# A change to a kernel

A Trainium2 kernel in raw Bass. Each change is traced through the code before it is run; then its result is given, and at the end why.

## The inputs

From the reference program:

~~~python
kernel_name = 'mk_decoder_postln_d1_seqx_r4_370b8a'
~~~

The reference program's inputs, by name, type and shape:

~~~text
x: float32 [2, 512, 1024]
ctx_4096: float32 [2, 1024, 1024]
L0_attn_w_q: float32 [1024, 4096]
L0_attn_w_k: float32 [1024, 1024]
L0_attn_w_v: float32 [1024, 1024]
L0_attn_w_o: float32 [4096, 1024]
L0_attn_w_lq: float32 [1024, 256]
L0_attn_w_lk: float32 [256, 4096]
L0_attn_w_lv: float32 [1024, 4096]
L0_attn_w_lo: float32 [4096, 1024]
L0_xattn_x1_scale: float32 [1]
L0_xattn_x1_zp: float32 [1]
L0_xattn_x2_scale: float32 [1]
L0_xattn_x2_zp: float32 [1]
L0_ffn_weight: float32 [1024, 1024]
~~~

## The kernel

This version passes the check below. Parts that the changes do not touch are left out, as marked.

~~~python
from contextlib import ExitStack
import numpy as np
import concourse.bass as bass
from concourse import mybir
ALU = mybir.AluOpType
ACT = mybir.ActivationFunctionType
F32 = mybir.dt.float32
F32R = mybir.dt.float32r
BF16 = mybir.dt.bfloat16
RMAX = bass.bass_isa.ReduceOp.max
P = 128
B, S, D = 2, 512, 1024
H, KVH, HD = 32, 8, 128
# ... lines 14 to 18 left out
TT = S // P
N = 512
# ... lines 21 to 27 left out
C_LK, C_KV, C_Q, C_LV, C_PREV, C_OWN, CHUNKS = 0, 2, 6, 14, 22, 30, 38
# ... lines 29 to 41 left out
UNITS = 8
# ... lines 43 to 73 left out
def scores_made(G, u, i, first=False):
# ... lines 75 to 89 left out
def unused(g, c):
    return isinstance(g, int) and g == 0 and C_PREV <= c < C_OWN
def chunk(b, g, c):
    return b * PER_BATCH + C_LQ + g * CHUNKS + c
def program(nc, wstream, xt, x, ctxt, wf, cos, sin, mask, ident, quant, out):
    ctx = ExitStack()
    with ctx:
        def sem(name):
            return ctx.enter_context(nc.semaphore(name))
# ... lines 99 to 122 left out
        with ExitStack() as mem:
# ... lines 124 to 132 left out
            o_hi, o_lo = (sb(n, [P, UNITS, S], F32R, mem) for n in ("o_hi", "o_lo"))
# ... lines 134 to 154 left out
        parked_0, parked = at(112, "parked_0", [P, D], F32), at(80, "parked", [P, TT - 1, D], F32)
        q2 = at(164, "q2", [P, KT, D], BF16)
        q1f, q1 = at(180, "q1f", [P, 2, D], F32), at(188, "q1", [P, 2, D], BF16)
        q1T_1 = at(192, "q1T_1", [P, 2, D], BF16)
        corr1 = at(196, "corr1", [P, D], F32)
        x_first = at(132, "x_first", [P, KT, S], F32)
        def tile(i):
            return xs[:, i] if i < TT else acc[:, i - TT]
        def product_of(t):
            return parked_0[:] if t == 0 else parked[:, t - 1]
        IS1, IS2, Z1, Z2, RZ1, RZ2, D1, D2, S12, KD, ND1, ND2 = range(12)
        XS, WS, INV, C1, C2, C3, EPS_AT, W_PART, W_RUN, W_ALL, X_PART, X_ALL, NRZ1 = range(12, 25)
        def col(c):
            return sc[:, c:c + 1]
        scratch = probs[:].rearrange("p a n -> p (a n)")
        rope_a = [scratch[:, 1024 * i:1024 * i + 512] for i in range(2)]
        rope_b = [scratch[:, 1024 * i + 512:1024 * i + 1024] for i in range(2)]
        v_raw = scratch[:, 2048:2560]
        def rope_at(i, late):
            return x_first[:, i - HG - 1] if late and i > HG else rope_a[i % 2]
        x_raw = [scratch[:, 1024 * i:1024 * (i + 1)] for i in range(2)]
        BANK_A = [ctx.enter_context(nc.psum_tensor(f"bank_a{i}", [P, N], F32)) for i in range(4)]
        BANK_B = [ctx.enter_context(nc.psum_tensor(f"bank_b{i}", [P, N], F32)) for i in range(4)]
        consts_in = sem("consts_in")
        x_in = [sem(f"x_in{i}") for i in range(2)]
        x_first_in = [sem(f"x_first_in{k}") for k in range(KT)]
        first_hi_done, first_lo_done = sem("first_hi_done"), sem("first_lo_done")
        x_hi_done = sem("x_hi_done")
        x_lo_done = sem("x_lo_done")
        acc_in = sem("acc_in")
        raw_in = [sem(f"raw_in{s}") for s in range(RAW)]
        hi_done = sem("hi_done")
        lo_done = sem("lo_done")
        chunk_used = sem("chunk_used")
        lq_ready, lq_hi_done, lq_lo_done = sem("lq_ready"), sem("lq_hi_done"), sem("lq_lo_done")
        lk_ready = sem("lk_ready")
        kv_ready = sem("kv_ready")
        q_ready = sem("q_ready")
        lv_ready = sem("lv_ready")
        rope_read = sem("rope_read")
        rope_sum = sem("rope_sum")
        rope_hi = sem("rope_hi")
        rope_lo = sem("rope_lo")
        v_copied = sem("v_copied")
        vT_ready, v_hi_done, v_lo_done = sem("vT_ready"), sem("v_hi_done"), sem("v_lo_done")
        lv_hi_done, lv_lo_done = sem("lv_hi_done"), sem("lv_lo_done")
        scores_ready = sem("scores_ready")
        scores_seen = sem("scores_seen")
        masked = sem("masked")
        exped = sem("exped")
        inverted = sem("inverted")
        normed = sem("normed")
# ... lines 207 to 212 stand in the diff
        added = sem("added")
        ln_stats, ln_moments = sem("ln_stats"), sem("ln_moments")
        ln_root, ln_inv, ln_done = sem("ln_root"), sem("ln_inv"), sem("ln_done")
        qv_in = sem("qv_in")
        stage_in = sem("stage_in")
        affine = sem("affine")
        piece_clipped = sem("piece_clipped")
        q2_done = sem("q2_done")
        q2_out = sem("q2_out")
        piece_turn = sem("piece_turn")
        wf_in = sem("wf_in")
        w_part_done, w_run_done = sem("w_part_done"), sem("w_run_done")
        w_scaled = sem("w_scaled")
        w_clipped, piece_hi_done, piece_lo_done = sem("w_clipped"), sem("piece_hi_done"), sem("piece_lo_done")
        wf_out, wf_hi_in, wf_lo_in = sem("wf_out"), sem("wf_hi_in"), sem("wf_lo_in")
        cols_added = sem("cols_added")
        q2_0_in = [sem(f"q2_0_in{h}") for h in range(2)]
        q2_in, xs_in = sem("q2_in"), sem("xs_in")
        r_out = sem("r_out")
        scalars = sem("scalars")
        tables = sem("tables")
        warm = sem("warm")
        dve_step = sem("dve_step")
        q1_shifted, q1_rounded, q1_done = sem("q1_shifted"), sem("q1_rounded"), sem("q1_done")
        q1T_ready, q1T_done = sem("q1T_ready"), sem("q1T_done")
        sums_scaled, sums_added, corr_added = sem("sums_scaled"), sem("sums_added"), sem("corr_added")
        colsum_ready, corr_done = sem("colsum_ready"), sem("corr_done")
        cross_ready, cross_summed = sem("cross_ready"), sem("cross_summed")
        r_stats = sem("r_stats")
        moments_ready, roots_ready = sem("moments_ready"), sem("roots_ready")
        shifts_ready = sem("shifts_ready")
        x2_done = sem("x2_done")
        x_max = sem("x_max")
        w_all, x_all = sem("w_all"), sem("x_all")
        x2T_ready = sem("x2T_ready")
        x2T_hi_done, x2T_lo_done = sem("x2T_hi_done"), sem("x2T_lo_done")
        ffn_ready, ffn_parked, ffn_read = sem("ffn_ready"), sem("ffn_parked"), sem("ffn_read")
        y_done, y_out = sem("y_done"), sem("y_out")
        def wait(eng, s, value):
            if not isinstance(value, int) or value > 0:
                eng.wait_ge(s, value)
        def bank_done(s, G, t, used):
            return (s, 3 * G + t + 1) if t < 3 else (chunk_used, used)
        def load_x(eng, b, quarter):
            if quarter >= 2:
                eng.wait_ge(x_lo_done, quarter - 1)
            eng.dma_start(x_raw[quarter % 2], xt[b, :, 1024 * quarter:1024 * (quarter + 1)])\
               .then_inc(x_in[quarter % 2], 16)
        def load_first(eng, kind, k):
            if kind == "x":
                eng.dma_start(x_first[:, k], xt[0, :, S * k:S * (k + 1)]).then_inc(x_first_in[k], 16)
# ... lines 264 to 268 left out
        def _(sp):
            def load(b, g, c, pos, n):
                slot = RAW_SLOT[pos]
# ... lines 272 to 283 left out
            def load_wf(b, g, j):
# ... lines 285 to 287 left out
                elif j or not isinstance(g, int) or g:
# ... lines 289 to 340 left out
            for c in range(CHUNKS):
                load(b, KVH - 1, c, c, chunk(b, 1, c))
                pieces(b, KVH - 1, c)
                if c == C_OWN:
# ... lines 345 to 376 left out
        def _(pool):
            def low(b, g, c, pos):
                if unused(g, c):
                    if c == C_PREV:
                        pool.wait_ge(lo_done, chunk(b, g, c))
                        pool.sem_inc(lo_done, C_OWN - C_PREV)
                    return
                pool.wait_ge(hi_done, chunk(b, g, c) + 1)
                r, s = RAW_SLOT[pos], SPLIT_SLOT[pos]
                nc.gpsimd.tensor_tensor(w_lo[:, s], w_raw[:, r], w_hi[:, s].bitcast(F32),
                                        ALU.subtract).then_inc(lo_done, 1)
# ... lines 388 to 391 left out
            def piece_low(m):
                pool.wait_ge(piece_hi_done, m + 1)
                nc.gpsimd.tensor_tensor(stage_w[:].bitcast(F32R), stage_w[:], piece_hi[:].bitcast(F32),
                                        ALU.subtract).then_inc(piece_lo_done, 1)
# ... lines 396 to 399 left out
            def behind_normalisation(G, c):
                if c < AHEAD:
                    pool.wait_ge(normed, 4 * (UNITS * (G - 1) + UNITS - 2 + c // 2 + 1))
                elif c > C_PREV + AHEAD:
                    pool.wait_ge(normed, 4 * (UNITS * G + (c - C_PREV - AHEAD) // 2 + 1))
            def group(b, g, first):
                G = g + KVH * b
                for c in range(CHUNKS):
                    if not first or (b == 0 and c >= C_OWN):
# ... lines 409 to 441 left out
        def _(act):
            def high(b, g, c, pos, n):
                r, s = RAW_SLOT[pos], SPLIT_SLOT[pos]
                if unused(g, c):
                    if c == C_PREV:
                        act.wait_ge(hi_done, chunk(b, g, c))
                        act.sem_inc(hi_done, C_OWN - C_PREV)
                    return
                steps = g - n[0]
                act.wait_ge(raw_in[r], 16 * (RAW_USE[n[1]] + steps * RAW_PER_GROUP[r]))
                if SPLIT_BACK[n[1]]:
                    act.wait_ge(chunk_used, chunk(b, g, c) - SPLIT_BACK[n[1]] + 1)
                nc.scalar.activation(w_hi[:, s], w_raw[:, r], ACT.Copy).then_inc(hi_done, 1)
            def high_ahead(b, g, c, table_g):
                c += AHEAD
                over = CHUNKS if table_g < KVH else C_TAIL
                if c < over:
                    high(b, g, c, c, (table_g, chunk(b, table_g, c)))
                elif table_g < KVH:
                    high(b, g + 1, c - CHUNKS, c - CHUNKS, (table_g + 1, chunk(b, table_g + 1, c - CHUNKS)))
                elif b + 1 < B:
                    c -= C_TAIL + C_LQ
                    high(b + 1, 0, c, LQ_POS + C_LQ + c, (0, chunk(b + 1, 0, c)))
            def split_x(b, quarter):
                if quarter == 0:
                    act.wait_ge(chunk_used, chunk(b - 1, KVH - 1, CHUNKS))
                    act.wait_ge(pT_ready, 3 * UNITS * KVH * b)
                    load_x(act, b, 0)
                    load_x(act, b, 1)
                elif quarter < 3:
                    load_x(act, b, quarter + 1)
                act.wait_ge(x_in[quarter % 2], 16 * (quarter // 2 + 1))
                nc.scalar.activation(xT_hi[:, 2 * quarter:2 * quarter + 2].rearrange("p k n -> p (k n)"),
                                     x_raw[quarter % 2], ACT.Copy).then_inc(x_hi_done, 1)
            def first_high(k):
                act.wait_ge(x_first_in[k], 16)
                nc.scalar.activation(xT_hi[:, k], x_first[:, k], ACT.Copy).then_inc(first_hi_done, 1)
            def rotated_high(G, i, hi, late=False):
                act.wait_ge(rope_sum, ROPES * G + i + 1)
                nc.scalar.activation(hi, rope_at(i, late), ACT.Copy).then_inc(rope_hi, 1)
            def exponentials(G, u, first, blocks=(0, 1, 2, 3)):
                before, latent = masked_before(G, u, first), not first and u % 4 >= 2
                for i in blocks:
                    qt, _, at, w = TRI[i]
                    part, low = probs[:, u % 2, at:at + w], row_min[:, u % 2, i:i + 1]
                    of = part
                    if latent and qt == 0:
                        of, low = first_scores[:, u % 2], first_min[:, u % 2:u % 2 + 1]
                    else:
                        act.wait_ge(masked, before + (min(i, 2) if latent else i) + 1)
                    nc.scalar.activation(part, of, ACT.Exp, bias=low, scale=-1.0,
                                         accum_out=row_sum[:, u % 2, i:i + 1]).then_inc(exped, 1)
            def pT_high(G, u, first):
                for i, (bank, at, w) in enumerate(pT_pieces(u, first)):
                    act.wait_ge(pT_ready, 3 * (UNITS * G + u) + i + 1)
                    nc.scalar.activation(pT_part(at, w)[0], BANK_B[bank][:, 0:w], ACT.Copy).then_inc(pT_hi_done, 1)
            def o_high(G, u, first):
                act.wait_ge(o_ready, UNITS * G + u + 1)
                w = N
                if not first and u % 4 < 2:
                    w = N - P
                    if u % 2 == 0:
                        nc.scalar.activation(last_out[:, 0], BANK_B[3][:, w:N], ACT.Copy)
                nc.scalar.activation(o_hi[:, u, 0:w], BANK_B[3][:, 0:w], ACT.Copy).then_inc(o_hi_done, 1)
            def last_high(G, j):
                act.wait_ge(last_summed, 2 * G + j + 1)
                nc.scalar.activation(o_hi[:, 4 * j:4 * j + 2, N - P:N], last_out[:], ACT.Copy).then_inc(last_hi_done, 1)
            def root_of_x1(b, t):
                n = TT * b + t
                act.wait_ge(ln_moments, n + 1)
                act.wait_ge(scalars, 1)
                nc.scalar.activation(spread[:, n:n + 1], moments[:, n, 1:2], ACT.Sqrt,
                                     bias=col(EPS_AT)).then_inc(ln_root, 1)
            def shift_piece(G, j):
                act.wait_ge(stage_in, 16 * (2 * G + j + 1))
                act.wait_ge(scalars, 1)
                nc.scalar.activation(stage[:], stage[:], ACT.Identity, bias=qv[:, 3:4],
                                     scale=col(IS2)).then_inc(affine, 1)
            def piece_high(m):
                act.wait_ge(w_clipped, m + 1)
                wait(act, wf_out, 32 * m)
                nc.scalar.activation(piece_hi[:], stage_w[:], ACT.Copy).then_inc(piece_hi_done, 1)
            def shift_x1(i):
                to = q1f_0 if i < TT else q1f
                act.wait_ge(ln_done, i + 1)
                if i >= TT:
                    act.wait_ge(chunk_used, B * PER_BATCH)
                if i % TT >= 2:
                    act.wait_ge(q1_done, i - 1)
                nc.scalar.activation(to[:, i % 2], acc[:, i % TT], ACT.Relu, bias=qv[:, 1:2],
                                     scale=col(IS1)).then_inc(q1_shifted, 1)
            def centre_q1(i):
                of = q1f_0 if i < TT else q1f
                to = q1_0[:, i] if i < TT else q1[:, i % 2]
                act.wait_ge(q1_rounded, i + 1)
                if i >= TT + 2:
                    act.wait_ge(q1T_ready, i - 1)
                nc.scalar.activation(to, of[:, i % 2], ACT.Identity, bias=col(NRZ1),
                                     accum_out=q1_sums[:, i:i + 1]).then_inc(q1_done, 1)
            def add_sums(i):
                act.wait_ge(q1_done, i + 1)
                nc.scalar.activation(q1_shift[:, i:i + 1], q1_sums[:, i:i + 1], ACT.Copy,
                                     scale=col(C3)).then_inc(sums_scaled, 1)
                act.wait_ge(sums_scaled, i + 1)
                nc.scalar.activation(acc[:, i % TT], acc[:, i % TT], ACT.Identity,
                                     bias=q1_shift[:, i:i + 1]).then_inc(sums_added, 1)
            def copy_q1T(i):
                act.wait_ge(q1T_ready, i + 1)
                bank = BANK_A[i] if i < TT else BANK_B[i % 2]
                to = q1T[:, i] if i < TT else q1T_1[:, i % 2]
                if i >= TT + 2:
                    act.wait_ge(cross_ready, 2 * TT + 2 * (i - TT - 1))
                nc.scalar.activation(to, bank[:].bitcast(BF16), ACT.Copy).then_inc(q1T_done, 1)
# ... lines 555 to 586 left out
            def group(b, g, tg):
# ... lines 588 to 590 left out
                def latent_values_high():
                    for t in range(TT):
                        act.wait_ge(*bank_done(lv_ready, G, t, chunk(b, g, C_PREV)))
                        bank = BANK_A if late else BANK_B
                        nc.scalar.activation(lv_hi[:, t], bank[t][:], ACT.Copy).then_inc(lv_hi_done, 1)
                for c in range(CHUNKS):
# ... lines 597 to 599 left out
                    if late and c == C_OWN - AHEAD:
# ... lines 601 to 610 left out
                    if c == 6:
                        act.wait_ge(chunk_used, chunk(b, g, C_Q))
                        nc.scalar.activation(v_raw, BANK_B[1][:], ACT.Copy).then_inc(v_copied, 1)
                    if c == 7:
                        rotated_high(G, 4, keys_hi[:, 0])
                    if c == 9:
                        act.wait_ge(vT_ready, G + 1)
                        nc.scalar.activation(v_hi[:].rearrange("p t n -> p (t n)"), BANK_B[2][:],
                                             ACT.Copy).then_inc(v_hi_done, 1)
# ... lines 620 to 655 left out
            for b in range(B):
# ... lines 657 to 668 left out
                for l in range(2):
                    act.wait_ge(*((chunk_used, chunk(b, 0, 0)) if l else (lq_ready, b + 1)))
                    nc.scalar.activation(lq_hi[:, l], BANK_B[l][:], ACT.Copy).then_inc(lq_hi_done, 1)
# ... lines 672 to 692 left out
            def x2T_high(i):
                for half in range(2):
                    act.wait_ge(x2T_ready, 2 * i + half + 1)
                    nc.scalar.activation(x2T_hi[i // TT][:, i % TT, N * half:N * (half + 1)],
                                         BANK_B[2 * (i % 2) + half][:], ACT.Copy).then_inc(x2T_hi_done, 1)
            def park(t):
                act.wait_ge(ffn_ready, 2 * t + 2)
                for half in range(2):
                    nc.scalar.activation(product_of(t)[:, N * half:N * (half + 1)],
                                         BANK_A[2 * (t % 2) + half][:], ACT.Copy).then_inc(ffn_parked, 1)
# ... lines 703 to 753 left out
            root(3, NT + 3)
            x2T_high(TT + 3)
            for i in range(TT, NT):
                root(i, NT + i)
        @block.vector
        def _(dve):
            def rotate(G, i, bank, ready, late):
                a, r = rope_at(i, late), rope_b[i % 2]
                if late and i > HG:
                    dve.wait_ge(rope_sum, ROPES * G + i - 1)
                elif i >= 2:
                    dve.wait_ge(rope_lo, ROPES * G + i - 1)
                dve.wait_ge(*ready)
                nc.vector.tensor_tensor(a, bank[:], cos_sb[:], ALU.mult)
                nc.vector.tensor_tensor(r[0:64], bank[64:128], sin_sb[64:128], ALU.mult)
                nc.vector.tensor_tensor(r[64:128], bank[0:64], sin_sb[0:64], ALU.mult).then_inc(rope_read, 1)
                dve.wait_ge(rope_read, ROPES * G + i + 1)
                nc.vector.tensor_tensor(a, a, r, ALU.add).then_inc(rope_sum, 1)
            def rotated_low(G, i, hi, lo, late=False):
                dve.wait_ge(rope_hi, ROPES * G + i + 1)
                nc.vector.tensor_tensor(lo, rope_at(i, late), hi.bitcast(F32), ALU.subtract).then_inc(rope_lo, 1)
            def mask_scores(G, u, first):
                def block(to, of, w, low):
                    nc.vector.tensor_tensor_reduce(
                        out=to, in0=of, in1=mask_sb[:, N - w:N], scale=-SCALE, scalar=3.4e38, op0=ALU.add,
                        op1=ALU.min, accum_out=low).then_inc(masked, 1)
                for i, (qt, bank, at, w) in enumerate(TRI):
                    if qt == 0 and not first and u % 4 >= 2:
                        continue
                    col = at - N * bank
                    if qt == 0:
                        col = PAIR_AT + P * (u % 2) if first else PAIR_AT
                    dve.wait_ge(scores_ready, scores_made(G, u, i, first))
                    if not first and u % 4 == 3 and bank == 2:
                        dve.wait_ge(last_made, 2 * G + u // 4 + 1)
                    dve.sem_inc(scores_seen, 1)
                    block(probs[:, u % 2, at:at + w], BANK_B[bank][:, col:col + w], w, row_min[:, u % 2, i:i + 1])
                if not first and u % 4 < 2:
                    block(first_scores[:, u % 2], BANK_B[2][:, PAIR_AT + P:PAIR_AT + 2 * P], P,
                          first_min[:, u % 2:u % 2 + 1])
            def normalise(G, u):
                dve.wait_ge(exped, 4 * (UNITS * G + u + 1))
                nc.vector.reciprocal(row_inv[:, u % 2], row_sum[:, u % 2]).then_inc(inverted, 1)
                dve.wait_ge(inverted, UNITS * G + u + 1)
                for i, (_, _, at, w) in enumerate(TRI):
                    part = probs[:, u % 2, at:at + w]
                    nc.vector.tensor_scalar(part, part, row_inv[:, u % 2, i:i + 1], None,
                                            ALU.mult).then_inc(normed, 1)
            def pT_low(G, u, first):
                for i, (bank, at, w) in enumerate(pT_pieces(u, first)):
                    hi, lo = pT_part(at, w)
                    dve.wait_ge(pT_hi_done, 3 * (UNITS * G + u) + i + 1)
                    nc.vector.tensor_tensor(lo, BANK_B[bank][:, 0:w], hi.bitcast(F32),
# ... lines 807 to 813 stand in the diff
                made = BANK_B[2][:, PAIR_AT:PAIR_AT + 2 * P]
                dve.wait_ge(o_hi_done, UNITS * G + 4 * j + 1)
                nc.vector.tensor_tensor(last_out[:, 0], made[:, 0:P], last_out[:, 0], ALU.add)
                nc.vector.tensor_copy(last_out[:, 1], made[:, P:2 * P]).then_inc(last_read, 1)
            def last_sum_of_second(G, j):
                dve.wait_ge(last_read, 2 * G + j + 1)
                nc.vector.tensor_tensor(last_out[:, 1], BANK_B[3][:, N - P:N], last_out[:, 1],
                                        ALU.add).then_inc(last_summed, 1)
            def last_low(G, j):
                dve.wait_ge(last_hi_done, 2 * G + j + 1)
                nc.vector.tensor_tensor(o_lo[:, 4 * j:4 * j + 2, N - P:N], last_out[:],
                                        o_hi[:, 4 * j:4 * j + 2, N - P:N].bitcast(F32),
                                        ALU.subtract).then_inc(last_lo_done, 1)
            def add_part(b, p, half, used, first):
                if first:
                    dve.wait_ge(acc_in, 16 * (b + 1 + (half if b else 0)))
                for t in range(TT):
                    dve.wait_ge(*bank_done(part_ready, p, t, used))
                    if not first:
                        dve.wait_ge(added, 4 * (p - 2) + t + 1)
                    where = acc[:, t, N * half:N * (half + 1)]
                    nc.vector.tensor_tensor(where, BANK_A[t][:], where, ALU.add).then_inc(added, 1)
            def quantise_piece(b, G, j):
                n = 2 * G + j
                dve.wait_ge(affine, n + 1)
                nc.vector.tensor_scalar(stage[:], stage[:], QMIN, QMAX, ALU.max, ALU.min).then_inc(piece_clipped, 1)
                dve.wait_ge(piece_clipped, n + 1)
                wait(dve, q2_out, 16 * n)
                dve.wait_ge(cols_added, n + b + 1)
                nc.vector.tensor_scalar(stage_q[:], stage[:], ROUND, col(RZ2), ALU.add,
                                        ALU.subtract).then_inc(q2_done, 1)
            def largest_weight(G, j):
                m = 2 * G + j
                dve.wait_ge(wf_in, 16 * (m + 1))
                wait(dve, w_run_done, m)
                nc.vector.tensor_reduce(col(W_PART), stage_w[:], mybir.AxisListType.X, ALU.max,
                                        apply_absolute_value=True).then_inc(w_part_done, 1)
                dve.wait_ge(w_part_done, m + 1)
                nc.vector.tensor_tensor(col(W_RUN), col(W_RUN), col(W_PART), ALU.max).then_inc(w_run_done, 1)
            def clip_weights(g, j):
                m = 2 * g + j
                dve.wait_ge(wf_in, 16 * (2 * KVH + m + 1))
                nc.vector.tensor_scalar(stage_w[:], stage_w[:], col(WS), FP8_MAX, ALU.mult, ALU.min).then_inc(w_scaled, 1)
                dve.wait_ge(w_scaled, m + 1)
                nc.vector.tensor_scalar(stage_w[:], stage_w[:], -FP8_MAX, None, ALU.max).then_inc(w_clipped, 1)
            def round_x1(i):
                at_i = (q1f_0 if i < TT else q1f)[:, i % 2]
                dve.wait_ge(q1_shifted, i + 1)
                nc.vector.tensor_scalar(at_i, at_i, QMAX, ROUND, ALU.min, ALU.add).then_inc(q1_rounded, 1)
            def cross_residual(t, half):
                n = TT * half + t
                dve.wait_ge(cross_ready, n + 1)
# ... lines 866 to 881 left out
            def layernorm_of_x1(b, t):
# ... lines 883 to 886 left out
                nc.vector.tensor_scalar(acc[:, t], acc[:, t], moments[:, n, 0:1], spread[:, n:n + 1],
                                        ALU.subtract, ALU.mult).then_inc(ln_done, 1)
# ... lines 889 to 898 left out
            def scalar_work():
# ... lines 900 to 905 left out
                for z, zc, rz, d, nd in ((z1, Z1, RZ1, D1, ND1), (z2, Z2, RZ2, D2, ND2)):
                    link(nc.vector.tensor_scalar(col(zc), z, QMIN, QMAX, ALU.max, ALU.min))
                    link(nc.vector.tensor_scalar(col(rz), col(zc), ROUND, None, ALU.add))
                    link(nc.vector.tensor_scalar(col(zc), col(rz), ROUND, None, ALU.subtract))
                    link(nc.vector.tensor_tensor(col(d), z, col(zc), ALU.subtract))
# ... lines 911 to 921 left out
            def group(b, g, first):
# ... lines 923 to 929 left out
                for i in range(ROPES):
# ... lines 931 to 937 left out
                    elif i not in (0, HG + 1):
                        rotated_low(G, i - 1, *tiles[i - 1][2:])
                    if i == HG:
# ... lines 941 to 944 left out
                        nc.vector.tensor_tensor(v_lo[:].rearrange("p t n -> p (t n)"), BANK_B[2][:],
                                                v_hi[:].bitcast(F32).rearrange("p t n -> p (t n)"),
                                                ALU.subtract).then_inc(v_lo_done, 1)
# ... lines 948 to 961 left out
                def latent_values_low():
                    for t in range(TT):
                        dve.wait_ge(lv_hi_done, TT * G + t + 1)
                        bank = BANK_A if late else BANK_B
                        nc.vector.tensor_tensor(lv_lo[:, t], bank[t][:], lv_hi[:, t].bitcast(F32),
                                                ALU.subtract).then_inc(lv_lo_done, 1)
# ... lines 968 to 1014 left out
            def x_low(b, quarter):
                dve.wait_ge(x_hi_done, quarter + 1)
                k = slice(2 * quarter, 2 * quarter + 2)
                nc.vector.tensor_tensor(xT_lo[:, k].rearrange("p k n -> p (k n)"), x_raw[quarter % 2],
                                        xT_hi[:, k].bitcast(F32).rearrange("p k n -> p (k n)"),
                                        ALU.subtract).then_inc(x_lo_done, 1)
# ... lines 1021 to 1029 left out
            def first_low(c):
                r, s = RAW_SLOT[LQ_POS + c], SPLIT_SLOT[LQ_POS + c]
                dve.wait_ge(hi_done, c + 1)
                nc.vector.tensor_tensor(w_lo[:, s], w_raw[:, r], w_hi[:, s].bitcast(F32),
                                        ALU.subtract).then_inc(lo_done, 1)
            nc.vector.memset(col_part[:, 0, 0:N // 2], 0.0).then_inc(warm, 1)
            for b in range(B):
                if b == 0:
                    for k in range(KT):
                        dve.wait_ge(first_hi_done, k + 1)
                        nc.vector.tensor_tensor(xT_lo[:, k], x_first[:, k], xT_hi[:, k].bitcast(F32),
                                                ALU.subtract).then_inc(first_lo_done, 1)
                        if k % 2:
                            first_low(k // 2)
                for l in range(2):
                    dve.wait_ge(lq_hi_done, 2 * b + l + 1)
                    nc.vector.tensor_tensor(lq_lo[:, l], BANK_B[l][:], lq_hi[:, l].bitcast(F32),
                                            ALU.subtract).then_inc(lq_lo_done, 1)
# ... lines 1048 to 1074 left out
            def layernorm(i, n, done):
                dve.wait_ge(roots_ready, n + 1)
                link(nc.vector.reciprocal(spread[:, i:i + 1], spread[:, i:i + 1]))
                nc.vector.tensor_scalar(tile(i), tile(i), moments[:, i, 0:1], spread[:, i:i + 1],
                                        ALU.subtract, ALU.mult).then_inc(done, 1)
# ... lines 1080 to 1088 left out
            def x2T_low(i):
                for half in range(2):
                    dve.wait_ge(x2T_hi_done, 2 * i + half + 1)
                    part = slice(N * half, N * (half + 1))
                    nc.vector.tensor_tensor(x2T_lo[i // TT][:, i % TT, part], BANK_B[2 * (i % 2) + half][:],
                                            x2T_hi[i // TT][:, i % TT, part].bitcast(F32),
                                            ALU.subtract).then_inc(x2T_lo_done, 1)
# ... lines 1096 to 1198 left out
            for half in range(2):
                where = tile(i)[:, N * half:N * (half + 1)]
                nc.vector.tensor_scalar(where, where, moments[:, i, 0:1], spread[:, i:i + 1],
                                        ALU.subtract, ALU.mult).then_inc(y_done, 1)
        @block.tensor
        def _(pe):
# ... lines 1205 to 1208 left out
            def weights(pos, a, z):
                s = SPLIT_SLOT[pos]
# ... lines 1211 to 1213 left out
            def scores(G, u, first, late):
# ... lines 1215 to 1220 left out
                elif u == 1:
# ... lines 1222 to 1225 left out
                for qt, bank, at, w in TRI:
# ... lines 1227 to 1232 left out
                    elif u == 0:
                        pe.wait_ge(lv_lo_done, TT * G + bank + 1)
                    if qt:
                        keys = keys_hi[:, of, 0:w], keys_lo[:, of, 0:w]
                        to = BANK_B[bank][:, col:col + w]
                    elif first:
                        keys = keys_hi[:, of, 0:P], keys_lo[:, of, 0:P]
                        to = BANK_B[bank][:, PAIR_AT + P * (u % 2):PAIR_AT + P * (u % 2) + P]
                    else:
                        keys = keys_hi[:, 0:h + 2:h + 1, 0:P], keys_lo[:, 0:h + 2:h + 1, 0:P]
                        to = BANK_B[bank][:, PAIR_AT:PAIR_AT + 2 * P].rearrange("p (a n) -> p a n", a=2)
                    last = product(to, q, keys, True, True)
                    if qt or u % 2 == 0 or not first:
                        last.then_inc(scores_ready, 1)
            def transposes(G, u, first):
                if u + 1 < UNITS:
                    pe.wait_ge(masked, masked_before(G, u + 2, first))
                else:
                    pe.wait_ge(pT_lo_done, 3 * (UNITS * G + u))
                pe.wait_ge(normed, 4 * (UNITS * G + u + 1))
                row = {qt: at for qt, _, at, _ in TRI}
                if not first and u % 4 == 2:
                    pe.wait_ge(last_read, 2 * G + u // 4 + 1)
                places = pT_places(u, first)
                for n, (kt, bank, col, _, _) in enumerate(places):
                    for qt in range(kt, TT):
                        src, dst = row[qt] + P * kt, col + P * (qt - kt)
                        last = nc.tensor.transpose(BANK_B[bank][:, dst:dst + P], probs[:, u % 2, src:src + P],
                                                   ident_sb[:])
                    if n + 1 == TT or places[n + 1][1] != bank:
                        last.then_inc(pT_ready, 1)
            def values(G, u, first, late):
                h, latent = unit(u, first)
                pe.wait_ge(pT_lo_done, 3 * (UNITS * G + u + 1))
                if u == (HG if late else 0):
                    pe.wait_ge(lv_lo_done, TT * G + TT)
                if u == 0:
                    pe.wait_ge(v_lo_done, G + 1)
                else:
                    pe.wait_ge(o_lo_done, UNITS * G + u)
                plain = not first and not latent
                if not first and u % 4 == 2:
                    pe.wait_ge(last_summed, 2 * G + u // 4 + 1)
                if plain and u % 2:
                    product(BANK_B[2][:, PAIR_AT:PAIR_AT + 2 * P], (v_hi[:, TT - 1], v_lo[:, TT - 1]),
                            pT_part(LAST + 256, 256), True, True).then_inc(last_made, 1)
                for kt, _, _, at, w in sorted(pT_places(u, first)):
                    if not latent:
                        v = v_hi[:, kt], v_lo[:, kt]
                    else:
                        v = lv_hi[:, kt, HD * h:HD * (h + 1)], lv_lo[:, kt, HD * h:HD * (h + 1)]
                    if plain and kt == TT - 1:
                        continue
                    last = product(BANK_B[3][:, P * kt:N], v, pT_part(at, w), kt == 0,
                                   kt == TT - (2 if plain else 1))
# ... lines 1288 to 1297 stand in the diff
                    last = product(BANK_A[t][:], o, weights(pos, 0, N), u == 0, u == 3)
                    if t == TT - 1:
                        last.then_inc(chunk_used, 1)
                    elif u == 3:
                        last.then_inc(part_ready, 1)
            def column_sums(b):
                pe.wait_ge(cols_added, (2 * KVH + 1) * (b + 1))
                for half in range(2):
                    nc.tensor.matmul(BANK_B[2 + half][:], ones[:], col_part[:, half], start=True,
                                     stop=True).then_inc(colsum_ready, 1)
            def transpose_q1(i):
                pe.wait_ge(q1_done, i + 1)
                bank = BANK_A[i] if i < TT else BANK_B[i % 2]
                of = q1_0[:, i] if i < TT else q1[:, i % 2]
                if i >= TT + 2:
                    pe.wait_ge(q1T_done, i - 1)
                for k in range(KT):
                    last = nc.tensor.transpose(bank[:].bitcast(BF16)[:, P * k:P * (k + 1)],
                                               of[:, P * k:P * (k + 1)], ident_b[:])
                last.then_inc(q1T_ready, 1)
            def early_cross(half, later):
                if not later:
                    pe.wait_ge(q2_0_in[half], 16)
                for k in range(4 * later, 4 * later + 4):
                    for t in range(TT):
                        if k == 0:
                            pe.wait_ge(*((cross_summed, t + 1) if half else (q1T_done, t + 1)))
                        last = nc.tensor.matmul(BANK_A[t][:], q1T[:, t, P * k:P * (k + 1)], q2_0[half][:, k],
                                                start=k == 0, stop=k == KT - 1)
                        if k == KT - 1:
                            last.then_inc(cross_ready, 1)
            def group(b, g, first):
                G = g + KVH * b
                p = 4 * KVH * b + 4 * g - 2
                for l in range(2):
                    split(b, g, C_LK + l)
                    if first:
                        pe.wait_ge(lq_lo_done, 2 * b + l + 1)
                    for h in range(HG):
                        if l == 0 and not first:
                            pe.wait_ge(added, 4 * (p - 1) + h + 1)
                        last = product(BANK_A[h][:], weights(C_LK + l, HD * h, HD * (h + 1)),
                                       (lq_hi[:, l], lq_lo[:, l]), l == 0, l == 1)
                        if h == HG - 1:
                            last.then_inc(chunk_used, 1)
                        elif l == 1:
                            last.then_inc(lk_ready, 1)
                if not first:
                    values(G - 1, UNITS - 1, False, False)
                if not (first and b == 0):
                    pe.wait_ge(pT_lo_done, 3 * UNITS * G)
                for c in range(4):
# ... lines 1350 to 1359 left out
                def queries(k, h):
# ... lines 1361 to 1364 left out
                    last = product(BANK_A[h][:], weights(C_Q + k, HD * h, HD * (h + 1)), xk(k),
                                   k == 0, k == KT - 1)
                    if h == HG - 1:
                        last.then_inc(chunk_used, 1)
                    elif k == KT - 1:
                        last.then_inc(q_ready, 1)
                for k in range(KT - LATE_AHEAD if late else KT):
                    for h in range(HG):
                        queries(k, h)
                    if k == 2:
                        pe.wait_ge(v_copied, G + 1)
                        if b == 0 and first:
                            pe.wait_ge(consts_in, 64)
                        if b and first:
                            pe.wait_ge(corr_done, 2)
                        for t in range(TT):
                            last = nc.tensor.transpose(BANK_B[2][:, P * t:P * (t + 1)], v_raw[:, P * t:P * (t + 1)],
                                                       ident_sb[:])
                        last.then_inc(vT_ready, 1)
                if late:
                    for h in range(HG):
                        for k in range(KT - LATE_AHEAD, KT):
                            queries(k, h)
                def queries_out(t):
                    return rope_read, ROPES * G + HG + 1 + t + 1
                def latent_values(k, tiles, banks):
                    if tiles[0] == 0:
                        split(b, g, C_LV + k)
                    for t in tiles:
                        if k == 0 and late:
                            pe.wait_ge(*queries_out(t))
                        elif k == 0:
                            held = ((rope_read, ROPES * G + HG + 1), (v_copied, G + 1), (v_lo_done, G + 1),
                                    (o_lo_done, UNITS * G))[t]
                            wait(pe, *held)
                        last = product(banks[t][:], xk(k, P * t, P * (t + 1)), weights(C_LV + k, 0, N),
                                       k == 0, k == KT - 1)
                        if t == TT - 1:
                            last.then_inc(chunk_used, 1)
                        elif k == KT - 1:
                            last.then_inc(lv_ready, 1)
                if late:
                    for t in range(TT):
                        for k in range(LATE_AHEAD):
                            latent_values(k, (t,), BANK_A)
                else:
                    for k in range(KT):
                        latent_values(k, range(TT), BANK_B)
                def prev(i):
                    if i == 0:
                        pe.wait_ge(o_lo_done, UNITS * G)
# ... lines 1416 to 1422 stand in the diff
                    free = queries_out if first else (lambda t: (added, 4 * (p + 1) + t + 1))
                    if late:
# ... lines 1425 to 1431 stand in the diff
                            pe.wait_ge(*queries_out(t))
                            transpose_q1(t)
                    if first and b and slot in CROSS_PARTS:
                        early_cross(*CROSS_PARTS[slot])
                    if late:
                        if slot in LATE_VALUES:
                            latent_values(LATE_VALUES[slot], range(TT), BANK_A)
                        if slot == max(LATE_VALUES):
                            nc.tensor.drain().then_inc(chunk_used, C_OWN - C_PREV)
                        if slot in LATE_PARTS:
                            own(LATE_PARTS[slot])
                        return
                    for i in (FIRST_PARTS[slot] if first else (slot,)):
                        prev(i) if i < 8 else own(i - 8)
                if first and not late:
                    nc.tensor.drain().then_inc(chunk_used, C_OWN - C_PREV)
                part(0)
                scores(G, 0, first, late)
                part(1)
                scores(G, 1, first, late)
                for u in range(UNITS):
                    if u < UNITS - 1:
                        part(2 * u + 2)
                    transposes(G, u, first)
                    if u < UNITS - 1:
                        part(2 * u + 3)
                    if u + 2 < UNITS:
                        scores(G, u + 2, first, late)
                    if u < UNITS - 1:
                        values(G, u, first, late)
                if first:
                    nc.tensor.drain().then_inc(last_made, 2)
            def last_output(b, i):
                p = 4 * KVH * (b + 1) - 2
                output(b, KVH, i, TAIL_POS + i, i, p, 4, lambda t: (added, 4 * (p - 1) + t + 1))
            pe.wait_ge(warm, 1)
            zeros = col_part[:, 0, 0:N // 2].bitcast(BF16)
            for n in range(WARM):
                nc.tensor.matmul(BANK_B[3][:], zeros[:, 0:P], zeros, start=True, stop=True)
            def latent_queries_first(c):
                n = chunk(0, 0, c - C_LQ) + 1
                steps = [(part, k, l) for part in range(3) for k in (2 * c, 2 * c + 1) for l in range(2)]
                if c == C_LQ - 1:
                    steps.sort(key=lambda a: a[2])
                for part, k, l in steps:
                    if part == 0:
                        pe.wait_ge(first_hi_done, k + 1)
                        pe.wait_ge(hi_done, n)
                    elif part == 1:
                        pe.wait_ge(first_lo_done, k + 1)
                    else:
                        pe.wait_ge(lo_done, n)
# ... lines 1484 to 1490 left out
            for b in range(B):
# ... lines 1492 to 1512 left out
                for i in range(C_TAIL // 2):
                    if i == 1:
                        values(KVH * (b + 1) - 1, UNITS - 1, False, False)
                    pe.wait_ge(o_lo_done, UNITS * KVH * (b + 1) - (3 - i))
# ... lines 1517 to 1545 left out
            def ffn(i, half):
# ... lines 1547 to 1552 left out
                elif i < TT + 2:
# ... lines 1554 to 1656 left out
~~~

## The check

Each version is built for the chip and then run in the instruction-level simulator with its race detector on. The run must end, and the outputs must be finite and agree with the reference within bounds. A version can fail by a data race, a semaphore race, a deadlock, NaN or inf, wrong values, a read of memory that it has not written, or a refusal by the build. The simulator fills memory that was never written with NaN and refuses most reads of bytes that still belong to an earlier tile.

## Change 1, to the kernel above

~~~diff
--- before.py
+++ after.py
@@ -207,6 +207,7 @@
         pT_ready = sem("pT_ready")
         pT_hi_done, pT_lo_done = sem("pT_hi_done"), sem("pT_lo_done")
         o_ready, o_hi_done, o_lo_done = sem("o_ready"), sem("o_hi_done"), sem("o_lo_done")
+        o_lo_half = sem("o_lo_half")
         last_made, last_read, last_summed = sem("last_made"), sem("last_read"), sem("last_summed")
         last_hi_done, last_lo_done = sem("last_hi_done"), sem("last_lo_done")
         part_ready = sem("part_ready")
@@ -807,7 +808,13 @@
                                             ALU.subtract).then_inc(pT_lo_done, 1)
             def o_low(G, u, first):
                 dve.wait_ge(o_hi_done, UNITS * G + u + 1)
-                w = N if first or u % 4 >= 2 else N - P
+                if first:
+                    nc.vector.tensor_tensor(o_lo[:, u, 0:N // 2], BANK_B[3][:, 0:N // 2],
+                                            o_hi[:, u, 0:N // 2].bitcast(F32), ALU.subtract).then_inc(o_lo_half, 1)
+                    nc.vector.tensor_tensor(o_lo[:, u, N // 2:N], BANK_B[3][:, N // 2:N],
+                                            o_hi[:, u, N // 2:N].bitcast(F32), ALU.subtract).then_inc(o_lo_done, 1)
+                    return
+                w = N if u % 4 >= 2 else N - P
                 nc.vector.tensor_tensor(o_lo[:, u, 0:w], BANK_B[3][:, 0:w], o_hi[:, u, 0:w].bitcast(F32),
                                         ALU.subtract).then_inc(o_lo_done, 1)
             def last_sum(G, j):
@@ -1288,10 +1295,12 @@
                 last.then_inc(o_ready, 1)
             def split(b, g, c):
                 pe.wait_ge(lo_done, chunk(b, g, c) + 1)
-            def output(b, g, c, pos, i, p, base, free):
+            def output(b, g, c, pos, i, p, base, free, second_half=0):
                 half, u = i // 4, i % 4
                 split(b, g, c)
                 for t in range(TT):
+                    if second_half and t == TT // 2:
+                        pe.wait_ge(o_lo_done, second_half)
                     if u == 0:
                         pe.wait_ge(*(free(t) if half == 0 else (added, 4 * p + t + 1)))
                     o = o_hi[:, base + u, P * t:P * (t + 1)], o_lo[:, base + u, P * t:P * (t + 1)]
@@ -1416,7 +1425,9 @@
                         pe.wait_ge(last_lo_done, 2 * G)
                     output(b, g, C_PREV + i, C_PREV + i, i, p, 4, queries_out)
                 def own(i):
-                    if i < 4:
+                    if i < 4 and first:
+                        pe.wait_ge(o_lo_half, (UNITS - 1) * b + i + 1)
+                    elif i < 4:
                         pe.wait_ge(o_lo_done, UNITS * G + i + 1)
                     if i == 0 and not first:
                         pe.wait_ge(last_lo_done, 2 * G + 1)
@@ -1425,7 +1436,7 @@
                         free = lambda t: (lv_lo_done, TT * G + t + 1)
                     if first and b:
                         free = lambda t: (cross_summed, TT + t + 1)
-                    output(b, g, C_OWN + i, C_OWN + i, i, p + 2, 0, free)
+                    output(b, g, C_OWN + i, C_OWN + i, i, p + 2, 0, free, UNITS * G + i + 1 if first and i < 4 else 0)
                 def part(slot):
                     if first and b and slot == 0:
                         for t in range(TT):
~~~

### Trace

1. The diff, hunk by hunk.
 - Hunk 1 adds one semaphore, `o_lo_half`.
 - Hunk 2 changes `o_low` on VectorE. With `first`, the single subtraction over `o_lo[:, u, 0:512]` from BANK_B[3] becomes two, columns 0:256 (increments `o_lo_half`) and 256:512 (increments `o_lo_done`). Otherwise `w` keeps its former value for `not first`.
 - Hunk 3 gives `output` a parameter `second_half`. When it is nonzero, PE waits at t == 2 for `o_lo_done >= second_half`.
 - Hunk 4 makes `own(i)` with `i < 4 and first` wait for `o_lo_half >= 7*b + i + 1`. The other groups keep their wait on `o_lo_done`.
 - Hunk 5 passes `UNITS * G + i + 1 if first and i < 4 else 0` as `second_half`.

2. Semaphore space. The printed names, with `x_first_in` (8), `x_in` (2), `q2_0_in` (2) and the `raw_in` list, come to roughly 120. The Trainium skill gives 256 per NeuronCore, of which some are reserved, and one more should fit. The value of RAW is left out, but it is a small ring of chunk slots. No tile is added.

3. Operand legality. Both new instructions read one PSUM tensor, BANK_B[3], and one SBUF tensor, `o_hi`, and write SBUF `o_lo`. The Trainium skill allows VectorE at most one PSUM tensor input, and that is respected. All three views are [128, 256]. Column 256 of fp32 is byte 1024, which is element aligned and inside the 2 KiB bank. `o_lo` stays F32R and `o_hi` is bitcast to F32 as before. Together 0:256 and 256:512 cover the full 0:512.

4. Does `o_lo_done` keep its count? The `first` branch puts one increment on the second instruction and then returns. The other branch has one too. So each unit still adds exactly one, and the waits at `UNITS * G + u` in `values` keep their numbers.

5. Does `o_lo_done` still mean that the whole of BANK_B[3] has been read? `values` for unit u+1 waits on `o_lo_done, UNITS * G + u + 1` and then overwrites BANK_B[3]. The 0:256 read is an earlier VectorE instruction than the one that carries the increment. The Trainium skill calls the VectorE queue strict FIFO and describes a pipe flush after each DVE operation, before the next starts. It warns that this does not make a same-engine read-after-write safe. Here the second half reads nothing that the first half writes, and the columns are disjoint. What matters is only that the earlier instruction has finished when the later one signals, and the FIFO with the flush gives that. The kernel uses the same shape in `rotate`, where three operations are covered by one `rope_read` on the last. This closes.

6. Do the reads in `output` match the halves? `o_lo[:, base + u, P*t:P*(t+1)]` with base 0 gives t=0 columns 0:128, t=1 128:256, t=2 256:384, t=3 384:512. P*2 = 256 = N // 2. The wait stands before `product` at t == TT // 2 = 2, so tiles 0 and 1 need only the first half, and tiles 2 and 3 come behind `o_lo_done`. No tile crosses the boundary.

7. Is `o_hi` ordered for those reads? `o_low` starts with `dve.wait_ge(o_hi_done, UNITS * G + u + 1)`, ahead of both halves. `o_high` with `first` writes w = N, the whole slot, in one ScalarE instruction. Meeting `o_lo_half` thus implies that all of `o_hi[:, u]` has landed.

8. Numbers for b = 0, G = 0. own(0) waits for `o_lo_half >= 1` and at t=2 for `o_lo_done >= 1`. own(2) waits for 3 and 3, own(3) for 4 and 4. Unit i adds the (i+1)th increment to each, so the values name unit i exactly.

9. Numbers for b = 1, G = 8. own(0) waits for `o_lo_half >= 8` and `o_lo_done >= 65`; own(3) waits for 11 and 68. The first is right only if the b = 0 first group added seven. If eight were added, the value 8 would already be met and tiles 0 and 1 could race with the VectorE write. If fewer were added, the wait would name a later unit. The VectorE call sites of `o_low` are left out. The printed PE side has `if u < UNITS - 1: values(G, u, first, late)` inside the group, that is seven units, and does unit 7 in the next group as `values(G - 1, UNITS - 1, False, False)`. A matching VectorE call passes False for unit 7, takes the plain branch with 7 % 4 = 3 and w = 512, and leaves `o_lo_half` at 7. The `UNITS - 1` in the wait agrees with this. What can be read is consistent; the call itself remains unseen.

10. Could a group called with `first` on PE not be `first` on VectorE? All the printed signatures are `group(b, g, first)`, and `late` is a further case tested separately. `late` also goes through `own`, with `free` on `lv_lo_done`. `o_low` takes `first`, not `late`, so the branches agree as far as printed.

11. Does anything after `own(i)` lose an order that the earlier wait gave? Between the new first wait and the t=2 wait PE runs only two `product` calls into BANK_A[0] and BANK_A[1], while VectorE may still read BANK_B[3] for columns 256:512. These are different banks, so there is no collision. After t=2 PE has observed the same `o_lo_done` value as before the change. For i ≥ 4, `half` is 1, and the slots 0 to 3 were already waited for by own(0) to own(3), since the chunks run in order. There `second_half` is 0 and the mid-loop wait is skipped, harmlessly.

12. Can the new waits deadlock? Both VectorE halves follow `o_hi_done` and have no wait between them. PE formerly needed `o_lo_done` before t=0, and now needs it only at t=2. At i=0 the t=2 wait stands before `free(2)`, but the former code also demanded `o_lo_done` before that. Every demand is therefore equal or later than before, and no new cycle can form.

13. Overwriting `o_lo` later. A following group writes slot u only after `o_ready` and `o_hi_done`, raised behind PE's own outputs in program order. The first half depends on the same wait. The other callers of `output`, `prev` and `last_output`, omit `second_half` and get 0. The conditional expression in `own` covers the whole sum, so it gives 0 for non-first groups, not a partial value.

14. Semaphore race. `o_lo_half` is incremented by VectorE alone, in order, and never cleared in the printed code. Its waits in b = 1 (8 to 11) lie above the b = 0 total of 7. `o_lo_done` likewise stays with VectorE.

15. Weighing. No fault follows from the printed lines. The riskiest new access is PE reading `o_lo[:, i, 0:256]` in batch 1 on `o_lo_half >= 7 + i + 1`. It is closed by the seven-unit pattern of `if u < UNITS - 1: values(...)` and the `False` given to unit 7, with the VectorE call left out. Next is BANK_B[3] being rewritten after only the second half signals, closed by VectorE's order. The forecast is that the check passes.

Verdict before the run: it passes the check (chance of passing: 90 in 100).

### Result

The version passed the check.

## Why change 1 passed

A near version failed with a data race:

~~~text
PsumBankConflict: PSUM bank conflict (core 0): DVE READ(bank_b3) and the earlier Activation READ(bank_b3) both use PSUM bank 7, partitions 0-31, and nothing orders them: the earlier instruction is Activation instruction #67 and engine DVE is only synchronized with Activation instructions through #66.
Prior Instruction I-2105 : ACT Activation out=[dt.float32r@o_hi_set+256:[[4096, 128], [1, 256]]] in=[dt.float32@bank_b3_set+256:[[512, 128], [1, 256]], 0, 1, 0] func=ActivationFunctionType.Copy  update:S[o_hi_done]++1
[cut]
~~~

From that version to this one:

~~~diff
--- before.py
+++ after.py
@@ -208,5 +208,5 @@
         pT_hi_done, pT_lo_done = sem("pT_hi_done"), sem("pT_lo_done")
         o_ready, o_hi_done, o_lo_done = sem("o_ready"), sem("o_hi_done"), sem("o_lo_done")
-        o_hi_half, o_lo_half = sem("o_hi_half"), sem("o_lo_half")
+        o_lo_half = sem("o_lo_half")
         last_made, last_read, last_summed = sem("last_made"), sem("last_read"), sem("last_summed")
         last_hi_done, last_lo_done = sem("last_hi_done"), sem("last_lo_done")
@@ -499,8 +499,4 @@
             def o_high(G, u, first):
                 act.wait_ge(o_ready, UNITS * G + u + 1)
-                if first:
-                    nc.scalar.activation(o_hi[:, u, 0:N // 2], BANK_B[3][:, 0:N // 2], ACT.Copy).then_inc(o_hi_half, 1)
-                    nc.scalar.activation(o_hi[:, u, N // 2:N], BANK_B[3][:, N // 2:N], ACT.Copy).then_inc(o_hi_done, 1)
-                    return
                 w = N
                 if not first and u % 4 < 2:
@@ -812,13 +808,11 @@
                                             ALU.subtract).then_inc(pT_lo_done, 1)
             def o_low(G, u, first):
+                dve.wait_ge(o_hi_done, UNITS * G + u + 1)
                 if first:
-                    dve.wait_ge(o_hi_half, (UNITS - 1) * (G // KVH) + u + 1)
                     nc.vector.tensor_tensor(o_lo[:, u, 0:N // 2], BANK_B[3][:, 0:N // 2],
                                             o_hi[:, u, 0:N // 2].bitcast(F32), ALU.subtract).then_inc(o_lo_half, 1)
-                    dve.wait_ge(o_hi_done, UNITS * G + u + 1)
                     nc.vector.tensor_tensor(o_lo[:, u, N // 2:N], BANK_B[3][:, N // 2:N],
                                             o_hi[:, u, N // 2:N].bitcast(F32), ALU.subtract).then_inc(o_lo_done, 1)
                     return
-                dve.wait_ge(o_hi_done, UNITS * G + u + 1)
                 w = N if u % 4 >= 2 else N - P
                 nc.vector.tensor_tensor(o_lo[:, u, 0:w], BANK_B[3][:, 0:w], o_hi[:, u, 0:w].bitcast(F32),
~~~

The change halves the VectorE subtraction that reads BANK_B[3], so the easiest break was a VectorE read of that bank beside the ScalarE copy of it. `dve.wait_ge(o_hi_done, UNITS * G + u + 1)` stands ahead of both halves, and `o_high` remains one activation over the whole slot. ScalarE has therefore finished with the bank before VectorE starts.

The near version split `o_high` too and released the first VectorE half on `o_hi_half`. The message names the result: ScalarE instruction #67, the activation on `bank_b3_set+256` that increments `o_hi_done`, against a DVE read synchronised only through #66. The columns are disjoint, but both use bank 7, partitions 0-31. The deciding rule is in the PSUM skill page and in the message: two engines must be ordered per bank and quadrant, reads against reads included.

On the PE side, `output` reads columns 0:256 of `o_lo` for t = 0 and 1 after `o_lo_half`, and waits for `o_lo_done` before t = 2. The products meanwhile write BANK_A, not BANK_B[3]. The next unit's `values` still waits for `o_lo_done`, incremented by the second, later half.

On a chip. No chip run of this version is shown, and a pass in the simulator leaves that open.

The trace in hindsight. The forecast was right. Step 7 holds the deciding fact, the `o_hi_done` wait ahead of both halves with one ScalarE write, but uses it only for `o_hi` data. Step 11 checks the bank only for PE, and no step puts the ScalarE read against the VectorE read.

Step 13 is loose in "`o_ready` and `o_hi_done`, raised behind PE's own outputs in program order": PE's program order covers only `o_ready`. ScalarE raises `o_hi_done`, but only after waiting for `o_ready`, so the order the step needs still holds.

Step 10 is false in "All the printed signatures are `group(b, g, first)`": the ScalarE one is `def group(b, g, tg)`, so how `o_high` gets its `first` is not printed.

Step 9 rested on the left-out VectorE call sites. The pass supports its seven increments per first group, since eight would let batch 1 pass a wait early and fewer would shift it. Step 2 estimated the semaphores with RAW left out; the build settles it.

To carry over. When a PSUM read is split so that a consumer can start sooner, check every pair of engines on that bank and quadrant, reads against reads included: disjoint columns do not separate them.
